# A change to a kernel

A Trainium2 kernel in raw Bass. Each change is traced through the code before it is run; then its result is given, and at the end why.

## The inputs

From the reference program:

~~~python
kernel_name = 'mk_conv_preact_d1_conv_nchw128_r2_c775bd'
_drawn_inputs = setup_inputs
def setup_inputs(seed: int=0):
    np.random.seed(seed)
    _w = jnp.asarray
    def _rec_inputs():
        import jax
        import jax.numpy as jnp
        _gk = jax.random.key(seed)
        x = -0.0002091 + 1 * jax.random.normal(jax.random.fold_in(_gk, 1), (32, 64, 56, 56), jnp.float32)
        return x
    x = _rec_inputs()
    def _L0_conv_setup():
        import jax, jax.numpy as jnp
        import numpy as np
        from jax import lax
        BN_EPS = 1e-05
        W_BITS = 8
        def quantize_weight(w, bits):
            qmax = 2.0 ** (bits - 1) - 1.0
            scale = jnp.max(jnp.abs(w)) / qmax
            wq = jnp.round(w / scale) * scale
            return w + lax.stop_gradient(wq - w)
        def conv3x3(x, w, b):
            y = lax.conv_general_dilated(x, w, window_strides=(1, 1), padding=((1, 1), (1, 1)), dimension_numbers=('NCHW', 'OIHW', 'NCHW'))
            return y + b[None, :, None, None]
        def batchnorm(x, gamma, beta):
            mu = jnp.mean(x, axis=(0, 2, 3), keepdims=True)
            var = jnp.var(x, axis=(0, 2, 3), keepdims=True)
            xhat = (x - mu) * lax.rsqrt(var + BN_EPS)
            return gamma[None, :, None, None] * xhat + beta[None, :, None, None]
        key = jax.random.key(seed)
        ks = jax.random.split(key, 5)
        N, C, H, W = (32, 64, 56, 56)
        x = jax.random.normal(ks[0], (N, C, H, W), dtype=jnp.float32)
        w1 = jax.random.normal(ks[1], (C, C, 3, 3), dtype=jnp.float32) * 0.05
        b1 = jax.random.normal(ks[2], (C,), dtype=jnp.float32) * 0.01
        w2 = jax.random.normal(ks[3], (C, C, 3, 3), dtype=jnp.float32) * 0.05
        b2 = jax.random.normal(ks[4], (C,), dtype=jnp.float32) * 0.01
        return {'x': x, 'w1': w1, 'b1': b1, 'gamma1': jnp.ones((C,), jnp.float32), 'beta1': jnp.zeros((C,), jnp.float32), 'w2': w2, 'b2': b2, 'gamma2': jnp.ones((C,), jnp.float32), 'beta2': jnp.zeros((C,), jnp.float32)}
    _L0_conv_all = _L0_conv_setup()
    _L0_conv_in = {k: v for k, v in _L0_conv_all.items() if k in ('w1', 'b1', 'gamma1', 'beta1', 'w2', 'b2', 'gamma2', 'beta2')}
    del _L0_conv_all
    return {'x': x, 'L0_conv_w1': _L0_conv_in['w1'], 'L0_conv_b1': _L0_conv_in['b1'], 'L0_conv_gamma1': _L0_conv_in['gamma1'], 'L0_conv_beta1': _L0_conv_in['beta1'], 'L0_conv_w2': _L0_conv_in['w2'], 'L0_conv_b2': _L0_conv_in['b2'], 'L0_conv_gamma2': _L0_conv_in['gamma2'], 'L0_conv_beta2': _L0_conv_in['beta2']}
def setup_inputs(seed=0):
    import zlib
    import numpy as np
    out = dict(_drawn_inputs(seed))
    spreads = {'L0_conv_gamma1': (1.0, 0.2),
     'L0_conv_beta1': (0.0, 0.1),
     'L0_conv_gamma2': (1.0, 0.2),
     'L0_conv_beta2': (0.0, 0.1)}
    factors = {}
    for name, (base, spread) in spreads.items():
        noise = np.random.default_rng([zlib.crc32(name.encode()), seed]).standard_normal(out[name].shape)
        drawn = base * np.exp(spread * noise) if base else spread * noise
        out[name] = jnp.asarray(drawn.astype(out[name].dtype))
    for name, factor in factors.items():
        out[name] = (out[name] * factor).astype(out[name].dtype)
    return out
~~~

## The kernel

This version passes the check below. Parts that the changes do not touch are left out, as marked.

~~~python
from contextlib import ExitStack
import concourse.bass as bass
from concourse import mybir
F32 = mybir.dt.float32
F16 = mybir.dt.float16
BF16 = mybir.dt.bfloat16
U32 = mybir.dt.uint32
ALU = mybir.AluOpType
ACT = mybir.ActivationFunctionType
AX = mybir.AxisListType
P = 128
GN_EPS = 1e-5
# ... lines 13 to 18 left out
def conv_block_kernel(nc, x, w1, b1, g1, be1, w2, b2, g2, be2, out):
    NIMG, C, H, W = x.shape
    assert C == 64 and H == 56 and W == 56 and NIMG == 32
    NP = NIMG // 2
    PIX = H * W
    J = H // 2
    KB = J + 1
    AREA = 2 * KB * W
    RB = 7
    CH = RB * W
    NQ = J // RB
    NT = C * 9
    RES = 13
# ... lines 32 to 38 stand in the diff
    PAIR2 = [*range(SPILL, NP), *range(SPILL)]
    SLOT2 = [t + SPILL if t < RES - SPILL else t - (RES - SPILL) for t in range(NP)]
    PAIR3 = [*PAIR2[SPILL:2 * SPILL], PAIR2[NP - 1], *PAIR2[2 * SPILL:NP - 1], *PAIR2[:SPILL]]
    SLOT3 = [*SLOT2[SPILL:2 * SPILL], None, *SLOT2[2 * SPILL:NP - 1], *SLOT2[SPILL:2 * SPILL]]
    FREE = SLOT2[NP - 1]
    IN_PSUM = SPILL
    CUTS = [[0, CH, 2 * CH, 4 * CH, 6 * CH, PIX], [0, 4 * CH, PIX]] + [[0, PIX]] * (NP - 2)
    PARTS = [NQ + 1 if u == IN_PSUM else len(CUTS[u]) - 1 for u in range(NP)]
# ... lines 47 to 61 stand in the diff
        def psum(name, shape, dt):
            return ctx.enter_context(nc.psum_tensor(name, shape, dt))
        def sem(name):
            return ctx.enter_context(nc.semaphore(name))
        y1_spill = nc.dram_tensor("y1_spill", [SPILL, P, AREA], F32, kind="Internal").ap()
        y2_spill = nc.dram_tensor("y2_spill", [SPILL, P, PIX], F32, kind="Internal").ap()
        slots = sb("slots", [P, RES, AREA], F32)
# ... lines 69 to 76 left out
        wraw = [part(NT)[0:C], part(NT)[0:C]]
        wq = [part(NT // 2).bitcast(BF16)[0:C].rearrange("o (t i) -> o t i", t=9) for _ in range(2)]
        identf = part(C)[0:C]
        identb = part(C // 2).bitcast(BF16)[0:C]
        wabsb = part(P)[0:C]
        par_rows = part(P)[0:32]
# ... lines 83 to 85 left out
        eye = part(32)
# ... lines 87 to 89 left out
        ytotal = part(2)
# ... lines 91 to 93 left out
        bn_avg = sb("bn_avg", [P, P], F32)
# ... lines 95 to 113 left out
        bn_mv = sb("bn_mv", [P, 2], F32)
        bn_acc = [sb(f"bn_acc{n}", [P, 2], F32) for n in (1, 2)]
# ... lines 116 to 119 left out
        stat_ps = psum("stat_ps", [P, 512], F32)
        wt_ps = psum("wt_ps", [P, 2 * 512], BF16)
        weights_loaded = [sem(f"weights_loaded{n}") for n in (1, 2)]
        params_loaded = sem("params_loaded")
# ... lines 124 to 128 left out
        params_spread = sem("params_spread")
        params_ready = sem("params_ready")
        absmax_ready = sem("absmax_ready")
        absmax_spread = sem("absmax_spread")
        qscale_ready = sem("qscale_ready")
        inverse_ready = sem("inverse_ready")
        rounded = sem("rounded")
        quantised = sem("quantised")
# ... lines 137 to 143 stand in the diff
        gn_swapped = sem("gn_swapped")
        gn_var_ready = sem("gn_var_ready")
        gn_sd_ready = sem("gn_sd_ready")
        gn_chain = sem("gn_chain")
        gn_pool = sem("gn_pool")
        gn_scale_ready = sem("gn_scale_ready")
        gn_coef_ready = sem("gn_coef_ready")
        act_ready = sem("act_ready")
        direct_act = [sem(f"direct_act{n}") for n in (1, 2)]
        hi_ready = [sem(f"hi_ready{n}") for n in (1, 2)]
        lo_ready = [sem(f"lo_ready{n}") for n in (1, 2)]
        round_done = [sem(f"round_done{n}") for n in (1, 2)]
        evacuated = [sem(f"evacuated{n}") for n in (1, 2)]
        bn_seen = [sem(f"bn_seen{n}") for n in (1, 2)]
# ... lines 158 to 161 left out
        bn_sums = [sem(f"bn_sums{n}") for n in (1, 2)]
        bn_combined = [sem(f"bn_combined{n}") for n in (1, 2)]
# ... lines 164 to 168 left out
        y1_spilled = [sem(f"y1_spilled{n}") for n in range(SPILL)]
        y1_loaded = [sem(f"y1_loaded{n}") for n in range(SPILL)]
        y2_spilled = [sem(f"y2_spilled{n}") for n in range(SPILL)]
        y2_loaded = [sem(f"y2_loaded{n}") for n in range(SPILL)]
# ... lines 173 to 178 left out
        first_stored = [sem(f"first_stored{n}") for n in range(SPILL + 1)]
        out_stored = sem("out_stored")
        A1, B1, A2 = bn_w[:, 0, 8:9], bn_w[:, 0, 9:10], bn_w[:, 1, 8:9]
        def pair_view(t, i):
            return t[2 * i:2 * i + 2].rearrange("n c h w -> (n c) (h w)")
        def piece(ap, ph, j):
            flat = lambda a: a.rearrange("p s r w -> p s (r w)")
            if ph == 0:
                v = ap[:, 0:2 * (J - 1) * W].rearrange("p (s r w) -> p s r w", s=2, w=W)
# ... lines 188 to 194 stand in the diff
        def slot_of(ph, t):
            return slots[:, (t % RES) if ph == 0 else SLOT2[t]]
        def hi_of(t):
            return split[:, t % 2, 0]
        def lo_of(t):
            return split[:, t % 2, 1]
        def round_rows(slot, ph, q):
            if ph == 0:
                v = slot.rearrange("p (s m) -> p s m", s=2)[:, :, W:]
            else:
                v = slot[:, 0:PIX].rearrange("p (s m) -> p s m", s=2)
            return v[:, :, q * CH:(q + 1) * CH]
        x3_buffers = [slots[:, FREE, 0:PIX], *(
            split[:, k].rearrange("p h a -> p (h a)").bitcast(F32)[:, 0:PIX] for k in range(2)), xa[:, 0:PIX]]
        spread_ps = stat_ps[:, 0:C]
        params_ps = stat_ps[:, C:C + 6]
        combined_ps = stat_ps[:, CH + 8:CH + 10]
# ... lines 212 to 215 left out
        def part_of(ap, u, k):
# ... lines 217 to 219 left out
            if k < NQ - 1:
                return halves[:, :, k * CH:(k + 1) * CH]
            return halves[:, k - (NQ - 1), (NQ - 1) * CH:NQ * CH]
        def sums_of(u, k):
            if u != IN_PSUM:
                return part_of(slots[:, SLOT3[u], 0:PIX], u, k)
            if k < NQ - 1:
                return conv_ps[:, BUF[k], :, 0:CH]
            return bank_of(1, NP - 1, NQ - 1, k - (NQ - 1))[:, 0:CH]
# ... lines 229 to 242 stand in the diff
                sp.wait_ge(evacuated[0], NQ * (t + 1))
                if t >= 1:
# ... lines 245 to 250 stand in the diff
                    sp.dma_start(y1_spill[n], slots[:, n]).then_inc(y1_spilled[n], 16)
                if t - 1 in SPILL_AT:
                    n = SPILL_AT.index(t - 1)
                    sp.wait_ge(y1_spilled[n], 16)
                    sp.dma_start(slots[:, n, 0:PIX], pair_view(x, RES + n)).then_inc(x_loaded[RES + n], 16)
            for t in range(SPILL):
                sp.wait_ge(evacuated[1], NQ * (t + 1))
                sp.dma_start(y2_spill[t], slots[:, SLOT2[t], 0:PIX]).then_inc(y2_spilled[t], 16)
            for t in range(SPILL):
                sp.wait_ge(evacuated[1], NQ * (t + SPILL + 1))
                sp.wait_ge(bn_seen[1], NQ * (t + 1))
                sp.wait_ge(y2_spilled[t], 16)
                sp.dma_start(slots[:, SLOT2[NP - SPILL + t]], y1_spill[t]).then_inc(y1_loaded[t], 16)
            sp.wait_ge(evacuated[1], NQ * (2 * SPILL + 1))
            sp.wait_ge(lo_ready[1], NQ)
            sp.dma_start(x3_buffers[3], pair_view(x, PAIR3[3])).then_inc(x3_loaded[3], 16)
            sp.wait_ge(lo_ready[1], NQ * NP)
            sp.dma_start(x3_buffers[0], pair_view(x, PAIR3[0])).then_inc(x3_loaded[0], 16)
            sp.wait_ge(round_done[1], NQ * (NP - 1))
            sp.dma_start(x3_buffers[1], pair_view(x, PAIR3[1])).then_inc(x3_loaded[1], 16)
            sp.wait_ge(round_done[1], NQ * NP)
            sp.dma_start(x3_buffers[2], pair_view(x, PAIR3[2])).then_inc(x3_loaded[2], 16)
            for u in range(NP):
                dst = pair_view(out, PAIR3[u])
                src = x3_buffers[3] if u == IN_PSUM else slots[:, SLOT3[u], 0:PIX]
                for k in range(PARTS[u]):
                    sp.wait_ge(out_ready, FIRST[u] + k + 1)
# ... lines 278 to 285 stand in the diff
        @block.gpsimd
        def _(pool):
            def evacuation_scale(n):
                pool.wait_ge(qscale_ready, n + 1)
                nc.gpsimd.tensor_scalar(evac_scale[:, n:n + 1], qscale[:, n:n + 1],
                                        1.0 / (GN_SCALE, BN_SCALE)[n], None, ALU.mult).then_inc(evac_scale_ready, 1)
                pool.wait_ge(evac_scale_ready, n + 1)
            nc.gpsimd.memset(identf, 0.0).then_inc(consts_set, 1)
# ... lines 294 to 297 left out
            nc.gpsimd.memset(bn_avg[:, :], 0.0).then_inc(consts_set, 1)
            nc.gpsimd.memset(neg_round, -ROUND).then_inc(consts_set, 1)
            nc.gpsimd.memset(pos_round, ROUND).then_inc(consts_set, 1)
            pool.wait_ge(consts_set, 7)
            evacuation_scale(0)
            pool.wait_ge(eye_made, 1)
            for a in range(4):
# ... lines 305 to 311 stand in the diff
            for t in range(NJ, NP):
                m = t % 2
                base = STEPS * (t - NJ)
                tmp = lambda c: gn_tmp[:, m, c:c + 1]
                pool.wait_ge(gn_swapped, t + 1)
                nc.gpsimd.tensor_tensor(tmp(0), gn_mv[:, m, 0:1], gn_swap[:, m, 0:1], ALU.subtract).then_inc(gn_pool, 1)
                nc.gpsimd.tensor_tensor(gn_sum[:, m, :], gn_mv[:, m, :], gn_swap[:, m, :], ALU.add).then_inc(gn_pool, 1)
                pool.wait_ge(gn_pool, base + 1)
                nc.gpsimd.tensor_scalar(tmp(1), tmp(0), tmp(0), 0.5, ALU.mult, ALU.mult).then_inc(gn_pool, 1)
                pool.wait_ge(gn_pool, base + 3)
                nc.gpsimd.tensor_scalar(tmp(2), gn_sum[:, m, 1:2], tmp(1), 2 * GN_EPS, ALU.add, ALU.add).then_inc(gn_pool, 1)
# ... lines 323 to 325 left out
                nc.gpsimd.tensor_scalar(tmp(4), tmp(3), tmp(3), tmp(2), ALU.mult, ALU.mult).then_inc(gn_pool, 1)
                pool.wait_ge(gn_pool, base + 6)
                nc.gpsimd.tensor_scalar(tmp(5), tmp(4), -0.5 * GN_GAIN, 1.5 * GN_GAIN, ALU.mult, ALU.add).then_inc(gn_pool, 1)
                pool.wait_ge(gn_pool, base + 7)
                nc.gpsimd.tensor_tensor(gn_s_all[:, t:t + 1], tmp(5), tmp(3), ALU.mult).then_inc(gn_scale_ready, 1)
                pool.wait_ge(gn_scale_ready, t - NJ + 1)
                nc.gpsimd.tensor_scalar(gn_b_all[:, t:t + 1], gn_s_all[:, t:t + 1], gn_sum[:, m, 0:1], -0.5, ALU.mult,
                                        ALU.mult).then_inc(gn_coef_ready, 1)
            evacuation_scale(1)
        @block.scalar
        def _(sc):
            sc.dma_start(wraw[0], w1.rearrange("o i a b -> o (i a b)")).then_inc(weights_loaded[0], 16)
            for r, v in enumerate((b1, g1, be1, b2, g2, be2)):
                sc.dma_start(par_rows[r:r + 1].rearrange("r (h c) -> r h c", h=2),
                             v.rearrange("(r c) -> r c", r=1).unsqueeze(1).to_broadcast([1, 2, C])).then_inc(params_loaded, 16)
            sc.dma_start(wraw[1], w2.rearrange("o i a b -> o (i a b)")).then_inc(weights_loaded[1], 16)
            def affine(ph, t):
                if ph == 0:
                    return ACT.Identity, gn_b_all[:, t:t + 1], gn_s_all[:, t:t + 1]
                return ACT.Relu, B1, A1
            def wait_source(ph, t):
                if ph == 0:
                    sc.wait_ge(gn_coef_ready, t + 1)
                elif t >= NP - SPILL:
                    sc.wait_ge(y1_loaded[t - (NP - SPILL)], 16)
                else:
                    sc.wait_ge(halo_done, 32 * (PAIR2[t] + 1))
            def hi_whole(ph, t):
                func, bias, scale = affine(ph, t)
                wait_source(ph, t)
                nc.scalar.activation(whole(hi_of(t), ph), whole(slot_of(ph, t), ph), func, bias=bias,
                                     scale=scale).then_inc(hi_ready[ph], NQ)
            def hi_piece(ph, t, j):
                func, bias, scale = affine(ph, t)
                if j == 0:
                    wait_source(ph, t)
                for h, a in zip(piece(hi_of(t), ph, j), piece(slot_of(ph, t), ph, j)):
                    ins = nc.scalar.activation(h, a, func, bias=bias, scale=scale)
                ins.then_inc(hi_ready[ph], 1)
            def hi_and_act(t, j):
                hi_piece(0, t, j)
                func, bias, scale = affine(0, t)
# ... lines 368 to 373 stand in the diff
                    if t == 0:
                        sc.wait_ge(hi_ready[1], NQ)
                        sc.wait_ge(direct_act[1], NQ)
                    else:
                        sc.wait_ge(lo_ready[1], 2 * NQ)
                dst = round_rows(slot_of(ph, t), ph, q)
                src, bias, scale = conv_ps[:, BUF[q], :, 0:CH], par[:, 3 * ph:3 * ph + 1], evac_scale[:, ph:ph + 1]
                total = None
                if ph == 0 and (t, q) in SUMMED:
                    n = SUMMED.index((t, q))
                    total = ysums[:, 0, n:n + 1]
                if (ph, t, q) == (0, NP - 1, NQ - 1):
                    nc.scalar.activation(dst[:, 1], src[:, 1], ACT.Identity, bias=bias, scale=scale).then_inc(half_taken, 1)
                    sc.wait_ge(half_seen, 1)
                    dst, src = dst[:, 0], src[:, 0]
                nc.scalar.activation(dst, src, ACT.Identity, bias=bias, scale=scale, accum_out=total).then_inc(evacuated[ph], 1)
            def sum_squares(t, q):
                if (t, q) in SUMMED:
                    n = SUMMED.index((t, q))
                    if n >= 2:
                        sc.wait_ge(squared, n - 1)
                    nc.scalar.activation(squares[n % 2], conv_ps[:, BUF[q], :, 0:CH], ACT.Square, bias=par[:, 0:1],
                                         scale=evac_scale[:, 0:1], accum_out=ysums[:, 1, n:n + 1]).then_inc(squared, 1)
            def weight_round(n):
# ... lines 398 to 406 stand in the diff
                nc.scalar.activation(gn_sd[:, :], gn_tmp[:, t % 2, 2:3], ACT.Sqrt).then_inc(gn_sd_ready, 1)
# ... lines 408 to 415 stand in the diff
            hi_and_act(0, 1)
            hi_and_act(0, 2)
            sc.wait_ge(params_ready, 1)
            sc.wait_ge(evac_scale_ready, 1)
            evacuate(0, 0, 0)
            hi_and_act(0, 3)
            evacuate(0, 0, 1)
            gn_sqrt(1)
            evacuate(0, 0, 2)
            hi_piece(0, 1, 0)
            evacuate(0, 0, 3)
            hi_and_act(1, 1)
            evacuate(0, 1, 0)
# ... lines 429 to 464 stand in the diff
            def bn_sqrt(ph):
                sc.wait_ge(bn_var_ready[ph], 1)
                nc.scalar.activation(bn_sd[:, ph:ph + 1], bn_w[:, ph, 3:4], ACT.Sqrt, scale=-1.0).then_inc(bn_sd_ready[ph], 1)
            bn_sqrt(0)
            sc.wait_ge(bn_coef_ready[0], 1)
            sc.wait_ge(evac_scale_ready, 2)
            for j in range(4):
                hi_piece(1, 0, j)
            evacuate(1, 0, 0)
            hi_piece(1, 1, 0)
            evacuate(1, 0, 1)
            hi_piece(1, 1, 1)
            hi_piece(1, 1, 2)
            evacuate(1, 0, 2)
# ... lines 479 to 486 left out
            sc.wait_ge(skip_coef, 3)
            for u in range(NP):
                if u >= 6:
                    if u - 4 == IN_PSUM:
                        sc.wait_ge(first_stored[IN_PSUM], 16 * PARTS[IN_PSUM])
                    else:
                        sc.wait_ge(out_ready, FIRST[u - 3])
                    sc.dma_start(x3_buffers[u % 4], pair_view(x, PAIR3[u])).then_inc(x3_loaded[u % 4], 16)
                if u >= NP - SPILL:
                    sc.wait_ge(y2_loaded[u - (NP - SPILL)], 16)
                bias, scale = skip_b[:, PAIR3[u]:PAIR3[u] + 1], A2
                if u == IN_PSUM:
                    sc.wait_ge(last_affine, 1)
                    bias, scale = bn_w[:, 1, 11:12], bn_w[:, 1, 10:11]
                for k in range(PARTS[u]):
                    y = sums_of(u, k)
                    nc.scalar.activation(y, y, ACT.Identity, bias=bias, scale=scale).then_inc(u_ready, 1)
        @block.vector
        def _(dve):
            def chain(semaphore):
                n = 0
                def step(ins):
                    nonlocal n
                    n += 1
                    ins.then_inc(semaphore, 1)
                    dve.wait_ge(semaphore, n)
# ... lines 513 to 515 left out
            def make_identities():
# ... lines 517 to 520 left out
                nc.vector.tensor_tensor(eye, idxt, idx, ALU.is_equal).then_inc(eye_made, 1)
# ... lines 522 to 525 left out
                nc.vector.tensor_copy(identb, identf).then_inc(ident_made, 1)
            def weight_absmax(n):
# ... lines 528 to 530 left out
                nc.vector.tensor_scalar(wabsb, ones[0:C, :], wabs[0:C, n:n + 1], None, ALU.mult).then_inc(absmax_ready, 1)
            def weight_scale(n):
                dve.wait_ge(absmax_spread, n + 1)
                setup_step(nc.vector.tensor_reduce(wstat[:, n:n + 1], spread_ps, AX.X, ALU.max))
                nc.vector.tensor_scalar(qscale[:, n:n + 1], wstat[:, n:n + 1], 1.0 / QMAX, None, ALU.mult).then_inc(qscale_ready, 1)
                dve.wait_ge(qscale_ready, n + 1)
                nc.vector.reciprocal(wstat[:, n + 2:n + 3], qscale[:, n:n + 1]).then_inc(inverse_ready, 1)
            def power_of_two():
# ... lines 539 to 544 left out
                setup_step(nc.vector.tensor_scalar(pow2[:, 1:2], pabs[:, 0:1], BN_SCALE, None, ALU.mult))
                setup_step(nc.vector.tensor_scalar(bn_affine[:, 0, 0:1], par[:, 1:2], 0.5, pow2[:, 1:2], ALU.mult, ALU.mult))
                setup_step(nc.vector.tensor_scalar(bn_affine[:, 0, 1:2], par[:, 2:3], pow2[:, 1:2], None, ALU.mult))
                setup_step(nc.vector.tensor_scalar(bn_affine[:, 1, 0:1], par[:, 4:5], 0.5, None, ALU.mult))
# ... lines 549 to 552 left out
            def conv2_matrix():
                dve.wait_ge(transposed, 2)
                nc.vector.tensor_scalar(wmat[1][:, :, :].rearrange("p t o -> p (t o)"), wt_ps[:, 0:NT], pow2[:, 0:1], None,
                                        ALU.mult).then_inc(wmat_ready, 1)
            def gn_stats(t, first=0, stop=NGN):
# ... lines 558 to 569 stand in the diff
            def gn_aggregate(t):
                m = t % 2
                dve.wait_ge(gn_tuples, t + 1)
                if t >= 2:
                    dve.wait_ge(gn_coef_ready, t - 1)
                nc.vector.bn_aggr(gn_mv[:, m, :], gn_tup[:, m].rearrange("p a b -> p (a b)")).then_inc(gn_aggregated, 1)
                dve.wait_ge(gn_aggregated, t + 1)
                nc.vector.stream_shuffle(gn_swap[:, m, :], gn_mv[:, m, :], [n ^ 1 for n in range(32)]).then_inc(gn_swapped, 1)
            def gn_variance(t):
# ... lines 579 to 581 left out
                nc.vector.tensor_tensor(gn_sum[:, m, :], gn_mv[:, m, :], gn_swap[:, m, :], ALU.add)
                gn_step(nc.vector.tensor_tensor(tmp(0), gn_mv[:, m, 0:1], gn_swap[:, m, 0:1], ALU.subtract))
                gn_step(nc.vector.tensor_scalar(tmp(1), tmp(0), tmp(0), 0.5, ALU.mult, ALU.mult))
                nc.vector.tensor_scalar(tmp(2), gn_sum[:, m, 1:2], tmp(1), 2 * GN_EPS, ALU.add, ALU.add).then_inc(gn_var_ready, 1)
            def gn_coefficients(t):
# ... lines 587 to 593 left out
                nc.vector.tensor_scalar(gn_b_all[:, t:t + 1], gn_s_all[:, t:t + 1], gn_sum[:, m, 0:1], -0.5, ALU.mult,
                                        ALU.mult).then_inc(gn_coef_ready, 1)
# ... lines 596 to 598 left out
            def area_of(ph, t, j):
                if apart(ph, t, j):
                    return slots[:, RES - 1] if ph == 0 else xa
                return slot_of(ph, t)
            def act(ph, t, j=None):
                scale, bias = (gn_s_all[:, t:t + 1], gn_b_all[:, t:t + 1]) if ph == 0 else (A1, B1)
                views = lambda ap: [whole(ap, ph)] if j is None else piece(ap, ph, j)
# ... lines 606 to 608 left out
                    dve.wait_ge(gn_coef_ready, t + 1)
                for a, s in zip(views(area_of(ph, t, j)), views(slot_of(ph, t))):
                    ins = nc.vector.tensor_scalar(a, s, scale, bias, ALU.mult, ALU.add)
                ins.then_inc(direct_act[ph], 1)
                acted[ph] += 1
# ... lines 614 to 621 stand in the diff
                    if ph == 0:
                        ins = nc.vector.tensor_tensor(l, a, h, ALU.subtract)
                    else:
                        ins = nc.vector.scalar_tensor_tensor(out=l, in0=a, scalar=0.0, in1=h, op0=ALU.max, op1=ALU.subtract)
                ins.then_inc(lo_ready[ph], NQ if j is None else 1)
            def act_and_lo(ph, t, j=None):
                act(ph, t, j)
                lo(ph, t, j)
            bn_steps = [chain(s) for s in bn_step]
            taken = [0, 0]
            def bn_stats(ph, *rounds):
                for t, q in rounds:
# ... lines 634 to 636 left out
                    first = BN_GROUPS[ph][g - 1] if g else 0
                    if n == first and g:
                        dve.wait_ge(bn_sums[ph], g)
                    last = (ph, t, q) == (0, NP - 1, NQ - 1)
                    raw = last or (ph, t) == (1, NP - 1)
                    if raw:
                        dve.wait_ge(round_done[ph], NQ * t + q + 1)
                        dve.wait_ge(evac_scale_ready, ph + 1)
                        rows = [bank_of(ph, t, q, s)[:, 0:CH] for s in range(2)]
                    else:
                        dve.wait_ge(evacuated[ph], NQ * t + q + 1)
                        rows = [round_rows(slot_of(ph, t), ph, q)[:, s] for s in range(2)]
                    for s in range(2):
                        if last and s == 1:
                            ins.then_inc(half_seen, 1)
                            dve.wait_ge(half_taken, 1)
                        ins = nc.vector.bn_stats(bn_tup[:, 2 * (n - first) + s, :], rows[s])
                    ins.then_inc(bn_seen[ph], 1)
                    taken[ph] += 1
                    if n + 1 == BN_GROUPS[ph][g]:
                        bn_accumulate(ph, first, n + 1, raw)
            def bn_accumulate(ph, first, stop, raw):
                step = bn_steps[ph]
                mean, second = bn_mv[:, 0:1], bn_mv[:, 1:2]
                dve.wait_ge(bn_seen[ph], stop)
                step(nc.vector.bn_aggr(bn_mv[:, :], bn_tup[:, 0:2 * (stop - first), :].rearrange("p a b -> p (a b)")))
                if raw:
# ... lines 664 to 671 stand in the diff
                step = bn_steps[0]
# ... lines 673 to 679 stand in the diff
                v = lambda c: bn_w[:, ph, c:c + 1]
                mean, neg_mean, neg_var, root = v(0), v(4), v(3), v(5)
                half_gamma, beta = bn_affine[:, ph, 0:1], bn_affine[:, ph, 1:2]
                dve.wait_ge(bn_combined[ph], 1)
                step(nc.vector.tensor_copy(bn_w[:, ph, 0:2], combined_ps))
                step(nc.vector.scalar_tensor_tensor(out=v(2), in0=mean, scalar=mean, in1=v(1), op0=ALU.mult, op1=ALU.subtract))
                nc.vector.tensor_scalar(neg_var, v(2), 0.0, BN_EPS, ALU.min, ALU.subtract).then_inc(bn_var_ready[ph], 1)
                step(nc.vector.tensor_scalar(neg_mean, mean, -1.0, None, ALU.mult))
                dve.wait_ge(bn_sd_ready[ph], 1)
                step(nc.vector.reciprocal(root, bn_sd[:, ph:ph + 1]))
                nc.vector.tensor_tensor(v(7), root, half_gamma, ALU.mult)
                step(nc.vector.scalar_tensor_tensor(out=v(6), in0=root, scalar=root, in1=neg_var, op0=ALU.mult, op1=ALU.mult))
                step(nc.vector.scalar_tensor_tensor(out=v(8), in0=v(6), scalar=3.0, in1=v(7), op0=ALU.add, op1=ALU.mult))
                shift = nc.vector.scalar_tensor_tensor(out=v(9), in0=v(8), scalar=neg_mean, in1=beta, op0=ALU.mult, op1=ALU.add)
                if ph == 0:
                    shift.then_inc(bn_coef_ready[0], 1)
                else:
                    nc.vector.tensor_scalar(v(10), v(8), evac_scale[:, 1:2], None, ALU.mult)
                    step(shift)
                    nc.vector.tensor_scalar(skip_b[:, :], gn_b_all[:, :], v(9), None, ALU.add).then_inc(skip_coef, 1)
                    dve.wait_ge(skip_coef, 3)
                    i = PAIR3[IN_PSUM]
                    nc.vector.tensor_scalar(v(11), v(8), par[:, 3:4], skip_b[:, i:i + 1], ALU.mult, ALU.add).then_inc(last_affine, 1)
            def skip_coefficients():
                nc.vector.tensor_scalar(skip_s[:, :], gn_s_all[:, :], 1.0 / GN_SCALE, None, ALU.mult).then_inc(skip_coef, 1)
                nc.vector.tensor_scalar(gn_b_all[:, :], gn_b_all[:, :], 1.0 / GN_SCALE, None, ALU.mult).then_inc(skip_coef, 1)
# ... lines 706 to 714 left out
            gn_aggregate(0)
# ... lines 716 to 719 left out
            lo(0, 0, 0)
            gn_stats(1, 0, 3)
            lo(0, 0, 1)
            gn_stats(1, 3, 5)
            lo(0, 0, 2)
            gn_stats(1, 5, NGN)
            gn_aggregate(1)
            gn_variance(1)
# ... lines 728 to 762 stand in the diff
                    weight_absmax(1)
                if t == NP - 3:
                    weight_scale(1)
                    power_of_two()
                if t == NP - 1:
# ... lines 768 to 771 left out
                else:
                    bn_stats(0, *BN_PLAN.get(t, ()))
                if t + 1 < NP:
                    act_and_lo(0, t + 1)
# ... lines 776 to 801 left out
            for u in range(NP):
                i = PAIR3[u]
                dve.wait_ge(x3_loaded[u % 4], XCOUNT[u])
                for k in range(PARTS[u]):
# ... lines 806 to 808 left out
                    nc.vector.scalar_tensor_tensor(out=y, in0=xs, scalar=skip_s[:, i:i + 1], in1=y, op0=ALU.mult,
                                                   op1=ALU.add).then_inc(sum_ready, 1)
                    dve.wait_ge(sum_ready, FIRST[u] + k + 1)
                    nc.vector.scalar_tensor_tensor(out=dst, in0=y, scalar=0.0, in1=xs, op0=ALU.max, op1=ALU.add).then_inc(out_ready, 1)
        @block.tensor
        def _(pe):
            def keep_warm(n, count):
                for _ in range(count):
                    nc.tensor.matmul(conv_ps[:, 0, 0, 0:CH], wmat[n][:, 0:2, :].rearrange("p t o -> p (t o)"),
                                     wmat[n][:, :, :].rearrange("p t o -> p (t o)")[:, 0:CH], start=True, stop=True)
            def spread_absmax(n):
# ... lines 820 to 827 stand in the diff
            TAPS = ((1, 1), (1, 0), (1, 2), (0, 1), (0, 0), (0, 2), (2, 1), (2, 0), (2, 2))
            def one_tile(ph, t, n, part, q, a, b, last):
                ky, kx = TAPS[n]
                src = part[C * a:C * a + C, t % 2]
                bank = bank_of(ph, t, q, a)[C * b:C * b + C, 0:CH].rearrange("p (r w) -> p r w", w=W)
                w0, w1 = max(0, 1 - kx), min(W, W + 1 - kx)
# ... lines 834 to 837 left out
                if ph == 0:
                    rows = src[:, 0:PIX].rearrange("p (r w) -> p r w", w=W)
                    top = J * b + RB * q + ky - 1
                else:
                    rows = src.rearrange("p (s r w) -> p s r w", s=2, w=W)[:, b]
# ... lines 843 to 849 left out
            def conv(ph, t, pieced=False, after=None):
                for q in range(NQ):
                    if q == 3 and (ph, t) == (1, NP - 1):
                        pe.wait_ge(bn_combined[0], 1)
# ... lines 854 to 858 left out
                    if ph == 0 and earlier in SUMMED:
                        pe.wait_ge(squared, SUMMED.index(earlier) + 1)
                    for part, ready in ((hi_all, hi_ready), (lo_all, lo_ready)):
# ... lines 862 to 868 left out
                                    mm = one_tile(ph, t, n, part, q, a, b, n == 8 and part is lo_all)
                    mm.then_inc(round_done[ph], 1)
                    if after and q in after:
                        after[q]()
            pe.wait_ge(ident_made, 1)
# ... lines 874 to 883 stand in the diff
            for t in range(NPC, NP - 4):
                conv(0, t)
            conv(0, NP - 4, False, {2: lambda: spread_absmax(1)})
            conv(0, NP - 3)
            conv(0, NP - 2, False, {2: lambda: weight_transposes(1)})
# ... lines 889 to 896 stand in the diff
            keep_warm(1, 16)
            bn_combine(0)
            keep_warm(1, 18)
            pe.wait_ge(evacuated[0], NQ * NP)
# ... lines 901 to 923 left out
~~~

## The check

Each version is built for the chip and then run in the instruction-level simulator with its race detector on. The run must end, and the outputs must be finite and agree with the reference within bounds. A version can fail by a data race, a semaphore race, a deadlock, NaN or inf, wrong values, a read of memory that it has not written, or a refusal by the build. The simulator fills memory that was never written with NaN and refuses most reads of bytes that still belong to an earlier tile.

## Change 1, to the kernel above

~~~diff
--- before.py
+++ after.py
@@ -32,7 +32,7 @@
     SPILL = NP - RES
     LEAD = 2
     NJ = 2
-    NPC = 4
+    NPC = 5
     BUF = (0, 1, 2, 1)
     GN_CHUNK = 8 * W
     NGN = PIX // GN_CHUNK
@@ -47,15 +47,16 @@
     FIRST = [sum(PARTS[:u]) for u in range(NP + 1)]
     XPARTS = [PARTS[u - 4] if 4 <= u < 6 else 1 for u in range(NP)]
     XCOUNT = [16 * sum(XPARTS[u % 4:u + 1:4]) for u in range(NP)]
-    ACT_MADE = [(t, j) for t in range(3) for j in range(1, 4)]
-    SUMMED = [(t, q) for t in range(4, 13) for q in (1, 0, 2, 3)] + [(13, 0), (13, 2), (14, 0), (14, 2), (15, 0)]
+    ACT_MADE = [*((t, j) for t in range(3) for j in range(1, 4)), (4, None)]
+    SUMMED = [(4, 0), (4, 2), (4, 3)] + [(t, q) for t in range(5, 13) for q in (1, 0, 2, 3)] + [(13, 0), (13, 2), (14, 0), (14, 2), (15, 0)]
     BN_PLAN = {4: [(0, 0)], 5: [(0, 1), (0, 2)], 6: [(0, 3), (1, 0)], 7: [(1, 1), (1, 2)], 8: [(1, 3), (2, 0)],
                9: [(2, 1), (2, 2)], 10: [(2, 3), (3, 0)], 11: [(3, 1), (3, 2)], 12: [(3, 3)],
-               14: [(13, 1), (13, 3), (14, 1)], 15: [(14, 3), (15, 1), (15, 2), (15, 3)]}
+               14: [(4, 1), (13, 1), (13, 3), (14, 1)], 15: [(14, 3), (15, 1), (15, 2), (15, 3)]}
     BN_ORDER = [[r for t in sorted(BN_PLAN) for r in BN_PLAN[t]], [(t, q) for t in range(NP) for q in range(NQ)]]
-    BN_GROUPS = ((16, 22, 23), (16, 32, 48, 60, 63, 64))
+    BN_GROUPS = ((16, 23, 24), (16, 32, 48, 60, 63, 64))
     assert sorted([*SUMMED, *BN_ORDER[0]]) == BN_ORDER[1]
     SPILL_AT = (6, 8, 10)
+    LOAD_BEHIND = {0: (5,), 1: (6,), 2: (7, 8), 3: (9, 10), 4: (11,), 5: (12,)}
     with ExitStack() as ctx:
         def sb(name, shape, dt):
             return ctx.enter_context(nc.sbuf_tensor(name, shape, dt))
@@ -137,7 +138,7 @@
         transposed = sem("transposed")
         wmat_ready = sem("wmat_ready")
         evac_scale_ready = sem("evac_scale_ready")
-        x0_loaded = [sem(f"x0_loaded{n}") for n in range(4)]
+        x0_loaded = [sem(f"x0_loaded{n}") for n in range(NGN)]
         x_loaded = [None, *[sem(f"x_loaded{t}") for t in range(1, NP)]]
         gn_tuples = sem("gn_tuples")
         gn_aggregated = sem("gn_aggregated")
@@ -188,7 +189,7 @@
                 first, stop = ((0, 10), (10, 17), (17, 24), (24, J - 1))[j]
                 return [flat(v[:, :, first:stop])] + ([ap[:, 2 * (J - 1) * W:PIX]] if j == 3 else [])
             v = ap.rearrange("p (s r w) -> p s r w", s=2, w=W)
-            first, stop = ((0, 10), (10, 17), (17, 24), (24, KB))[j]
+            first, stop = ((0, 9), (9, 16), (16, 23), (23, KB))[j]
             return [flat(v[:, :, first:stop])]
         def whole(ap, ph):
             return ap[:, 0:PIX] if ph == 0 else ap
@@ -229,14 +230,17 @@
         block = ctx.enter_context(nc.Block())
         @block.sync
         def _(sp):
-            rows = 16 * W
-            for n in range(4):
-                stop = min(PIX, (n + 1) * rows)
-                sp.dma_start(slots[:, 0, n * rows:stop], pair_view(x, 0)[:, n * rows:stop]).then_inc(x0_loaded[n], 16)
-            for t in range(1, RES - 1):
-                sp.dma_start(slots[:, t, 0:PIX], pair_view(x, t)).then_inc(x_loaded[t], 16)
-            sp.wait_ge(lo_ready[0], NQ + 1)
-            sp.dma_start(slots[:, RES - 1, 0:PIX], pair_view(x, RES - 1)).then_inc(x_loaded[RES - 1], 16)
+            for n in range(NGN):
+                cols = slice(n * GN_CHUNK, (n + 1) * GN_CHUNK)
+                sp.dma_start(slots[:, 0, cols], pair_view(x, 0)[:, cols]).then_inc(x0_loaded[n], 16)
+            def load_in_quarters(t):
+                n = PIX // 4
+                for k in range(4):
+                    sp.dma_start(slots[:, t, k * n:(k + 1) * n], pair_view(x, t)[:, k * n:(k + 1) * n]).then_inc(x_loaded[t], 16)
+            for t in range(1, 4):
+                load_in_quarters(t)
+            sp.wait_ge(round_done[0], 1)
+            load_in_quarters(4)
             for t in range(NP):
                 s = t % RES
                 v = slots[:, s].rearrange("p (s r w) -> p s r w", s=2, w=W)
@@ -245,6 +249,10 @@
                     sp.wait_ge(halo_done, 32 * t)
                 sp.dma_start(v[C:P, :, 0, :], v[0:C, :, J, :]).then_inc(halo_done, 16)
                 sp.dma_start(v[0:C, :, 0, :], v[C:P, :, 1, :]).then_inc(halo_done, 16)
+                for later in LOAD_BEHIND.get(t, ()):
+                    if later == RES - 1:
+                        sp.wait_ge(lo_ready[0], NQ + 1)
+                    load_in_quarters(later)
                 if t in SPILL_AT:
                     n = SPILL_AT.index(t)
                     sp.wait_ge(bn_seen[0], BN_ORDER[0].index((n, NQ - 1)) + 1)
@@ -278,8 +286,8 @@
                     sp.dma_start(part_of(dst, u, k), part_of(src, u, k)).then_inc(first_stored[u] if u <= SPILL else out_stored, 16)
                     if u < 2:
                         sp.dma_start(part_of(x3_buffers[u], u, k), part_of(pair_view(x, PAIR3[u + 4]), u, k)).then_inc(x3_loaded[u], 16)
-                if SPILL < u <= 2 * SPILL:
-                    n = u - SPILL - 1
+                if 1 <= u <= SPILL:
+                    n = u - 1
                     sp.wait_ge(first_stored[n], 16 * PARTS[n])
                     sp.dma_start(slots[:, SLOT3[n], 0:PIX], y2_spill[n]).then_inc(y2_loaded[n], 16)
             sp.wait_ge(out_stored, 16 * (NP - 1 - SPILL))
@@ -305,7 +313,7 @@
                 rows = slice(32 * a, 32 * a + 32)
                 for h in range(2):
                     cols = slice(C * h + 32 * (a % 2), C * h + 32 * (a % 2) + 32)
-                    nc.gpsimd.tensor_scalar(bn_avg[rows, cols], eye[rows, :], 0.5 / NP, None,
+                    nc.gpsimd.tensor_scalar(bn_avg[rows, cols], eye[rows, :], 0.5 / (NP * NQ), None,
                                             ALU.mult).then_inc(averages_made, 1)
                     pool.wait_ge(averages_made, 2 * a + h + 1)
             STEPS = 7
@@ -368,6 +376,10 @@
                 for a in piece(slot_of(0, t), 0, j):
                     ins = nc.scalar.activation(a, a, func, bias=bias, scale=scale)
                 ins.then_inc(act_ready, 1)
+            def act_whole(t):
+                func, bias, scale = affine(0, t)
+                a = whole(slot_of(0, t), 0)
+                nc.scalar.activation(a, a, func, bias=bias, scale=scale).then_inc(act_ready, 1)
             def evacuate(ph, t, q):
                 sc.wait_ge(round_done[ph], NQ * t + q + 1)
                 if ph == 1 and q == 0 and t < 2:
@@ -398,9 +410,10 @@
                 sc.wait_ge(inverse_ready, n + 1)
                 nc.scalar.activation(wraw[n], wraw[n], ACT.Identity, bias=pos_round,
                                      scale=wstat[0:C, n + 2:n + 3]).then_inc(rounded, 1)
-            def weight_quantise(n):
-                sc.wait_ge(rounded, n + 1)
-                nc.scalar.activation(wq[n], wraw[n].rearrange("o (i t) -> o t i", t=9), ACT.Identity,
+            def weight_quantise(n, first, stop):
+                if first == 0:
+                    sc.wait_ge(rounded, n + 1)
+                nc.scalar.activation(wq[n][:, first:stop], wraw[n].rearrange("o (i t) -> o t i", t=9)[:, first:stop], ACT.Identity,
                                      bias=neg_round).then_inc(quantised, 1)
             def gn_sqrt(t):
                 sc.wait_ge(gn_var_ready, t + 1)
@@ -408,8 +421,9 @@
             sc.wait_ge(consts_set, 7)
             nc.scalar.activation(warm[:, :], ones[:, 0:1], ACT.Sqrt)
             weight_round(0)
+            weight_quantise(0, 0, 5)
             gn_sqrt(0)
-            weight_quantise(0)
+            weight_quantise(0, 5, 9)
             hi_piece(0, 0, 0)
             sc.wait_ge(params_spread, 1)
             nc.scalar.copy(par[:, :], params_ps).then_inc(params_ready, 1)
@@ -429,36 +443,41 @@
             hi_and_act(1, 2)
             evacuate(0, 1, 1)
             hi_and_act(1, 3)
+            hi_piece(0, 2, 0)
             evacuate(0, 1, 2)
-            hi_piece(0, 2, 0)
+            hi_and_act(2, 1)
             evacuate(0, 1, 3)
-            hi_and_act(2, 1)
             hi_and_act(2, 2)
             evacuate(0, 2, 0)
+            hi_and_act(2, 3)
             evacuate(0, 2, 1)
-            hi_and_act(2, 3)
             hi_piece(0, 3, 0)
             evacuate(0, 2, 2)
             hi_piece(0, 3, 1)
+            hi_piece(0, 3, 2)
             evacuate(0, 2, 3)
-            hi_piece(0, 3, 2)
             hi_piece(0, 3, 3)
             evacuate(0, 3, 0)
             hi_whole(0, 4)
             evacuate(0, 3, 1)
+            act_whole(4)
             evacuate(0, 3, 2)
             for t in range(4, NP):
                 evacuate(0, t - 1, 3)
                 sum_squares(t - 1, 3)
+                if t == 4:
+                    evacuate(0, t, 0)
                 if t + 1 < NP:
                     hi_whole(0, t + 1)
-                evacuate(0, t, 0)
+                if t > 4:
+                    evacuate(0, t, 0)
                 evacuate(0, t, 1)
                 sum_squares(t, 1)
                 sum_squares(t, 0)
                 if t == NP - 3:
                     weight_round(1)
-                    weight_quantise(1)
+                    weight_quantise(1, 0, 5)
+                    weight_quantise(1, 5, 9)
                 evacuate(0, t, 2)
                 sum_squares(t, 2)
             evacuate(0, NP - 1, 3)
@@ -558,12 +577,12 @@
                 m = t % 2
                 if first == 0:
                     if t >= 1:
-                        dve.wait_ge(x_loaded[t], 16)
+                        dve.wait_ge(x_loaded[t], 64 if t < RES else 16)
                     if t >= 2:
                         dve.wait_ge(gn_aggregated, t - 1)
                 for n in range(first, stop):
-                    if t == 0 and n % 2 == 0:
-                        dve.wait_ge(x0_loaded[n // 2], 16)
+                    if t == 0:
+                        dve.wait_ge(x0_loaded[n], 16)
                     ins = nc.vector.bn_stats(gn_tup[:, m, n, :], slots[:, t % RES, n * GN_CHUNK:(n + 1) * GN_CHUNK])
                 if stop == NGN:
                     ins.then_inc(gn_tuples, 1)
@@ -614,8 +633,9 @@
             def lo(ph, t, j=None):
                 views = lambda ap: [whole(ap, ph)] if j is None else piece(ap, ph, j)
                 dve.wait_ge(hi_ready[ph], NQ * t + (NQ if j is None else j + 1))
-                if ph == 0 and (t, j) in ACT_MADE:
-                    dve.wait_ge(act_ready, ACT_MADE.index((t, j)) + 1)
+                made = (t, j) if (t, j) in ACT_MADE else (t, None)
+                if ph == 0 and made in ACT_MADE:
+                    dve.wait_ge(act_ready, ACT_MADE.index(made) + 1)
                 else:
                     dve.wait_ge(direct_act[ph], acted[ph])
                 for a, h, l in zip(views(area_of(ph, t, j)), views(hi_of(t)), views(lo_of(t))):
@@ -664,8 +684,12 @@
                     scale = evac_scale[:, ph:ph + 1]
                     nc.vector.tensor_scalar(mean, mean, scale, par[:, 3 * ph:3 * ph + 1], ALU.mult, ALU.add)
                     step(nc.vector.tensor_scalar(second, second, scale, scale, ALU.mult, ALU.mult))
-                step(nc.vector.scalar_tensor_tensor(out=second, in0=mean, scalar=mean, in1=second, op0=ALU.mult, op1=ALU.add))
-                nc.vector.scalar_tensor_tensor(out=bn_acc[ph][:, :], in0=bn_mv[:, :], scalar=float(stop - first) / NQ,
+                ins = nc.vector.scalar_tensor_tensor(out=second, in0=mean, scalar=mean, in1=second, op0=ALU.mult, op1=ALU.add)
+                if stop == BN_GROUPS[ph][-1]:
+                    ins.then_inc(bn_sums[ph], 1)
+                    return
+                step(ins)
+                nc.vector.scalar_tensor_tensor(out=bn_acc[ph][:, :], in0=bn_mv[:, :], scalar=float(stop - first),
                                                in1=bn_acc[ph][:, :], op0=ALU.mult, op1=ALU.add).then_inc(bn_sums[ph], 1)
                 dve.wait_ge(bn_sums[ph], BN_GROUPS[ph].index(stop) + 1)
             def bn_add_summed():
@@ -673,7 +697,7 @@
                 dve.wait_ge(evacuated[0], NQ * (NP - 1) + 1)
                 dve.wait_ge(squared, len(SUMMED))
                 step(nc.vector.tensor_reduce(ytotal, ysums, AX.X, ALU.add))
-                step(nc.vector.scalar_tensor_tensor(out=bn_acc[0][:, :], in0=ytotal, scalar=1.0 / PIX, in1=bn_acc[0][:, :],
+                step(nc.vector.scalar_tensor_tensor(out=bn_acc[0][:, :], in0=ytotal, scalar=0.5 / CH, in1=bn_acc[0][:, :],
                                                     op0=ALU.mult, op1=ALU.add))
             def bn_coefficients(ph):
                 step = chain(bn_chain[ph])
@@ -728,35 +752,40 @@
             lo(0, 0, 3)
             gn_coefficients(1)
             act(0, 1, 0)
-            gn_stats(2, 0, 2)
+            gn_stats(2, 0, 3)
             lo(0, 1, 0)
-            gn_stats(2, 2, 4)
+            gn_stats(2, 3, 6)
             lo(0, 1, 1)
-            gn_stats(2, 4, NGN)
+            gn_stats(2, 6, NGN)
             gn_aggregate(2)
+            gn_stats(3, 0, 2)
             lo(0, 1, 2)
-            gn_stats(3, 0, 3)
+            gn_stats(3, 2, 5)
             lo(0, 1, 3)
-            gn_stats(3, 3, NGN)
+            gn_stats(3, 5, 6)
+            act_and_lo(0, 2, 0)
+            gn_stats(3, 6, NGN)
             gn_aggregate(3)
-            act_and_lo(0, 2, 0)
             lo(0, 2, 1)
             gn_stats(4, 0, 3)
             lo(0, 2, 2)
             gn_stats(4, 3, NGN)
             gn_aggregate(4)
             lo(0, 2, 3)
+            gn_stats(5, 0, 2)
             act_and_lo(0, 3, 0)
-            gn_stats(5, 0, 2)
             act_and_lo(0, 3, 1)
+            gn_stats(5, 2, NGN)
+            gn_aggregate(5)
             act_and_lo(0, 3, 2)
-            gn_stats(5, 2, 5)
             act_and_lo(0, 3, 3)
-            gn_stats(5, 5, NGN)
-            gn_aggregate(5)
-            act_and_lo(0, 4)
+            gn_stats(6, 0, 4)
+            for j in range(4):
+                lo(0, 4, j)
+            gn_stats(6, 4, NGN)
+            gn_aggregate(6)
             for t in range(4, NP):
-                if t + LEAD < NP:
+                if 4 < t < NP - LEAD:
                     gn_stats(t + LEAD)
                     gn_aggregate(t + LEAD)
                 if t == NP - 4:
@@ -820,8 +849,9 @@
                 pe.wait_ge(absmax_ready, n + 1)
                 nc.tensor.transpose(spread_ps, wabsb, identf).then_inc(absmax_spread, 1)
             def weight_transposes(n):
-                pe.wait_ge(quantised, n + 1)
                 for tap in range(9):
+                    if tap in (0, 5):
+                        pe.wait_ge(quantised, 2 * n + (1 if tap == 0 else 2))
                     for h in range(2):
                         mm = nc.tensor.transpose(wt_ps[C * h:C * h + C, tap * C:tap * C + C], wq[n][:, tap, :], identb)
                 mm.then_inc(transposed, 1)
@@ -874,10 +904,11 @@
             pe.wait_ge(consts_set, 7)
             spread_absmax(0)
             keep_warm(1, 10)
+            pe.wait_ge(qscale_ready, 1)
+            pe.wait_ge(params_loaded, 6 * 16)
+            nc.tensor.transpose(params_ps, par_rows[0:6], identf[0:6, 0:6]).then_inc(params_spread, 1)
             weight_transposes(0)
             keep_warm(1, 2)
-            pe.wait_ge(params_loaded, 6 * 16)
-            nc.tensor.transpose(params_ps, par_rows[0:6], identf[0:6, 0:6]).then_inc(params_spread, 1)
             pe.wait_ge(wmat_ready, 1)
             for t in range(NPC):
                 conv(0, t, True)
@@ -889,8 +920,10 @@
             conv(0, NP - 1)
             def bn_combine(ph):
                 pe.wait_ge(averages_made, 8)
+                pe.wait_ge(bn_sums[ph], len(BN_GROUPS[ph]) - 1)
+                nc.tensor.matmul(combined_ps, bn_avg[:, :], bn_acc[ph][:, :], start=True, stop=False)
                 pe.wait_ge(bn_sums[ph], len(BN_GROUPS[ph]))
-                nc.tensor.matmul(combined_ps, bn_avg[:, :], bn_acc[ph][:, :], start=True, stop=True).then_inc(bn_combined[ph], 1)
+                nc.tensor.matmul(combined_ps, bn_avg[:, :], bn_mv[:, :], start=False, stop=True).then_inc(bn_combined[ph], 1)
             pe.wait_ge(evacuated[0], NQ * NP - 3)
             pe.wait_ge(squared, len(SUMMED))
             pe.wait_ge(wmat_ready, 2)
~~~

### Trace

1. The diff, hunk by hunk.
 - NPC 4→5.
 - `ACT_MADE`, `SUMMED`, `BN_PLAN`, `BN_GROUPS` and `LOAD_BEHIND` change.
 - `x0_loaded` grows from 4 to NGN semaphores.
 - Phase 1 piece rows shift.
 - SP loads in chunks and quarters, behind halos; y2 reloads move to u=1..3.
 - `bn_avg` becomes 0.5/(NP*NQ).
 - `act_whole(4)` is new; weight quantising is split.
 - ScalarE order changes; DVE stats waits and `lo` lookup change.
 - `bn_accumulate` returns early for the last group; the summed scale changes.
 - DVE prologue order changes.
 - PE: transposes wait by tap, the params transpose moves, and `bn_combine` becomes two matmuls into `combined_ps`.

2. Do the lists still match? `SUMMED` holds 3+32+5=40 rounds. The plan holds 16 up to (3,3), four at t=14 and four at t=15, so 24. 40+24=64 satisfies the assert. Groups end at 16, 23 and 24; index 22 is (15,2), and index 23 is (15,3) alone. ScalarE makes squares in the order (4,0), (4,2), (4,3), (5,1), (5,0), the order of `SUMMED`. Closed.

3. Do the loads meet their waits? NGN is 3136/448=7, one semaphore per chunk. Four quarters give `x_loaded[t]` 64, and the wait is `64 if t < RES else 16`; pairs 13..15 still load once. Load 5 follows `evacuated[0]` 4, load 6 follows 8, 7 and 8 follow 12, and 12 follows 24 plus `lo_ready[0]` 5. DVE reaches stats(6) after `lo(0,3,3)` and stats(12) at t=10. No needed evacuation depends on a later load, so no cycle forms.

4. Can evacuation of pair 4 overwrite what `lo(0,4,j)` still reads? Round 0 writes slot rows 1..7 and 30..36; piece 0 covers rows 0..9 and 27..36. Round 1 writes 8..14 and 37..43, inside pieces 0 and 1 (0..16, 27..43). Round 2 writes 15..21 and 44..50, inside pieces 0..2 (0..23, 27..50). Round 3 needs all pieces. `round_done` follows those `lo` pieces, so this closes.

5. Does `lo(0,4,j)` wait for the right act? (4,j) is absent, so `made` is (4,None), index 9, and the wait is `act_ready` 10. ScalarE makes nine pieces, then `act_whole(4)`, after `hi_whole(0,4)`. The split buffer of pair 4 belonged to pair 2, whose round 3 was evacuated earlier. Closed.

6. Does the reordered prologue deadlock? `hi_piece(0,2,0)` needs coefficient 3; DVE aggregates pair 2 after `lo(0,1,1)`, before `lo(0,1,2)`. `hi_piece(0,3,0)` needs coefficient 4; pair 3 is aggregated after `lo(0,2,0)`, which evacuation (2,0) needs anyway. `evacuate(0,4,0)` precedes `hi_whole(0,5)`, and `lo(0,4,0)` does not need `hi_whole(0,5)`. `4 < t < NP - LEAD` issues stats 7..15 once each. No cycle.

7. Phase 1 pieces: round q reads slot rows 7q..7q+8, so rounds 0, 1, 2 need rows up to 8, 15, 22. The cuts 9, 16, 23 hold exactly those. Evacuation of round 0 writes row 28, a piece 3 row, but the printed waits for t=0 and t=1 demand all pieces first.

8. The averages: each group adds its count times its mean, the last group enters with weight 1, and the summed part is total/(2·CH), a sum of round means. There are 64 rounds and two partition halves, so 1/128 = 0.5/64. Phase 1's last group is 64−63=1, also weight 1. Values agree.

9. Weights: `quantised` counts 1, 2 for n=0 and 3, 4 for n=1, matching `2 * n + ...`. The moved params transpose writes the bank of `spread_ps`; `qscale_ready` 1 comes after the DVE reduce that reads it. This bank is kept clear. The y2 reload at u=1..3 waits for `first_stored[n]`, and SLOT3 repeats the same three slots. Closed.

10. `bn_combine` in phase 0: the first matmul waits for `bn_sums[0]` 2 and reads `bn_acc[0]`. `bn_add_summed` also writes `bn_acc[0]`; its call is in left-out lines, so its place against the second group is not shown. `bn_mv` is next written only after `bn_combined[0]`. Nothing is decided here.

11. `bn_combine` in phase 1: which bank does the early matmul write, and who is in it? `combined_ps` is `stat_ps[:, CH + 8:CH + 10]`. PSUM has 8 banks: `conv_ps` uses BUF 0..2 times two, six in all; `stat_ps` is 2 KiB, one bank; `wt_ps` is 1024 BF16, one bank. `sums_of` for IN_PSUM keeps rounds 0..2 of t=15 in all six `conv_ps` banks, while round 3 is held at `bank_of(1, NP - 1, NQ - 1, s)`. All live together, so round 3's two halves must be in `stat_ps` and `wt_ps`; the wait on `bn_combined[0]` before q==3 agrees.

12. What orders the two? DVE closes group 63 and raises `bn_sums[1]` to 5. It then waits for `round_done[1]` 64 and runs `bn_stats` on both round 3 banks, one being `stat_ps`. PE, after conv(1,15), now waits only for `bn_sums[1]` 5 and issues the `start=True` matmul into `stat_ps`. Before, the count 6 came after DVE's last reads. Now neither waits for the other: PE needs 5 and its own order; DVE needs 5 and round 64. The columns are disjoint, but the Trainium skill's PSUM page says a TensorE write and a VectorE read on one bank and quadrant collide even at disjoint columns. `bn_avg` is 128 wide, so all quadrants are written.

13. Could something else close it? The averages wait is long satisfied. The tail of the PE stream is partly left out, and an extra wait there is not shown. The printed `bn_combine` holds no wait on `bn_seen[1]` 64. The second matmul waits for 6 and is safe.

14. Counts, slots, scales and prologue order all close. The remaining fault is the first matmul of `bn_combine(1)` against DVE's `bn_stats` of round (15,3) in the `stat_ps` bank, with step 10 as a second, undecided spot of the same kind. The forecast is a race in a PSUM bank.

Verdict before the run: it fails with a data race (chance of passing: 30 in 100).

### Result

The version failed with a data race.

~~~text
PsumBankConflict: PSUM bank conflict (core 0): DVE READ(stat_ps) and the earlier PE WRITE(stat_ps) both use PSUM bank 6, partitions 0-31, and nothing orders them: the earlier instruction is PE instruction #9496 and engine DVE is only synchronized with PE instructions through #9495.
Prior Instruction I-11928 :  PE Matmult wait:S[bn_sums2]>=5 out=[dt.float32@stat_ps_set+400:[[512, 128], [1, 2]]] in=[dt.float32@bn_acc2_set:[[2, 128], [1, 2]], dt.float32@bn_avg_set:[[128, 128], [1, 128]]] start_tensor_calc=True stop_tensor_calc=False tile_size=(128, 128) tile_position=(0, 0) 
Current Instruction I-1997 : DVE BNStats wait:S[evac_scale_ready]>=2 out=[dt.float32@bn_tup_set:[[192, 128], [1, 6]]] in=[dt.float32@stat_ps_set:[[512, 128], [1, 392]]] 
~~~

## Trying a fix

Step 12 found it: PE #9496 is the first matmul of `bn_combine(1)`, released by `bn_sums2` at 5, against the `bn_stats` read of `stat_ps` in bank 6. PE must wait for all of `bn_seen[ph]`, which also orders step 10's likely `bn_acc[0]` write.

~~~diff
--- before.py
+++ after.py
@@ -922,4 +922,5 @@
                 pe.wait_ge(averages_made, 8)
                 pe.wait_ge(bn_sums[ph], len(BN_GROUPS[ph]) - 1)
+                pe.wait_ge(bn_seen[ph], len(BN_ORDER[ph]))
                 nc.tensor.matmul(combined_ps, bn_avg[:, :], bn_acc[ph][:, :], start=True, stop=False)
                 pe.wait_ge(bn_sums[ph], len(BN_GROUPS[ph]))
~~~

The counts are 24 in phase 0 and 64 in phase 1, each raised by the last `bn_stats`, so the raw reads finish before the first matmul. That statistic needs only convolution rounds and evacuation, never the combine, so no cycle forms. The split matmul stays ahead of the last aggregation. What remains is a fault in left-out lines or the output phase that this report hid; it looks unlikely. Chance of passing: 86 in 100.

The patched version passed the check.

The run confirms that the wait ends the conflict in the simulator; the patched version was not run on a chip. It cures phase 1 and adds order in phase 0, where it gives up overlap, resting on a guess about unprinted calls. "needs only convolution rounds and evacuation" omits `bn_sums` and `evac_scale_ready`. "stays ahead of the last aggregation" is not ensured: both may start after `bn_seen`. No run tested the phase 0 wait alone.

## Why change 1 failed

The Trainium skill's PSUM page gives the rule: a TensorE write and a VectorE read collide per bank and quadrant, even at disjoint columns. Before the change the single matmul waited for `len(BN_GROUPS[ph])`, 6 in phase 1, which DVE raises after its last `bn_stats`. By the same page a chip is harmed when the accesses overlap: `PSUM_COLLISION` and mostly wrong data for the reader. No chip run is shown.

The trace in hindsight. The forecast was right. Steps 11 and 12 decided it: the bank count placed round 3 in `stat_ps`, and the comparison of 5 with 6 showed the lost order. The message bears out both.

Step 10 left the place of `bn_add_summed` open because its call is not printed. The patched version also waits in phase 0, so its pass does not decide whether that matmul needed the wait. Step 13 depended on unprinted waits at the tail of PE; the message shows that none of them orders this pair.

To carry over. When a matmul is split so that its first part runs behind an earlier semaphore count, list every read or write by another engine that nothing yet orders at that count and that touches the output's PSUM bank in the quadrants the matmul writes, whatever the columns. Check the writes to the matmul's operands as well.
